# A change to a kernel

A Trainium2 kernel in raw Bass. Each change is traced through the code before it is run; then its result is given, and at the end why.

## The inputs

From the reference program:

~~~python
kernel_name = 'mk_gnn_resnorm_d4_gnn_r8_40c523'
~~~

The reference program's inputs, by name, type and shape:

~~~text
x: float32 [6250, 96]
src: int32 [106250]
dst: int32 [106250]
edge_attr_96: float32 [106250, 96]
edge_weight: float32 [106250]
L0_gnn_Wq: float32 [96, 96]
L0_gnn_bq: float32 [96]
L0_gnn_Wk: float32 [96, 96]
L0_gnn_bk: float32 [96]
L0_gnn_We: float32 [96, 96]
L0_gnn_be: float32 [96]
L0_gnn_Wv: float32 [96, 96]
L0_gnn_bv: float32 [96]
L1_gnn_W_self1: float32 [96, 96]
L1_gnn_W_neigh1: float32 [96, 96]
L1_gnn_W_pool: float32 [96, 96]
L1_gnn_b_pool: float32 [96]
L1_gnn_W_self2: float32 [96, 96]
L1_gnn_W_neigh2: float32 [96, 96]
L1_gnn_g1: float32 [96]
L1_gnn_beta1: float32 [96]
L1_gnn_g2: float32 [96]
L1_gnn_beta2: float32 [96]
L2_gnn_weight: float32 [96, 96]
L2_gnn_bias: float32 [96]
L3_gnn_W: float32 [96, 96]
L3_gnn_bias: float32 [96]
L3_gnn_gamma: float32 [96]
L3_gnn_beta: float32 [96]
~~~

## The kernel

This version passes the check below. Parts that the changes do not touch are left out, as marked.

~~~python
from contextlib import ExitStack
import concourse.bass as bass
from concourse import mybir
P = 128
TQ = 4
QE = TQ * P
GQ = 4
GP = GQ // 2
CT = 4
CN = CT * P
HEADS = 8
RJ = 8
PARTS = 3
LN_EPS = 1e-5
BN_EPS = 1e-5
BN_DIM = 6
ALU = mybir.AluOpType
ACT = mybir.ActivationFunctionType
F32 = mybir.dt.float32
BF16 = mybir.dt.bfloat16
I32 = mybir.dt.int32
AX_X = mybir.AxisListType.X
def node_tiles(n):
    return -(-n // P)
def q_tiles(n):
    return -(-(n + P) // P)
def edge_tiles(e):
    return -(-e // (P * TQ * GQ)) * TQ * GQ
def wait(eng, sem, value):
    if isinstance(value, int) and value <= 0:
        return
    if isinstance(sem, Signal):
        eng.wait_ge(sem.sem, value + sem.base)
    else:
        eng.wait_ge(sem, value)
def counts(done):
    return done.sem if isinstance(done, Signal) else done
class Signal:
    def __init__(self, sem, base):
        self.sem, self.base = sem, base
class Steps:
    def __init__(self, eng, sem, pin):
        self.eng, self.sem, self.n, self.pin = eng, sem, 0, pin
    def did(self, ins):
        ins.then_inc(self.sem, 1)
        self.n += 1
    def settle(self):
        self.eng.wait_ge(self.sem, self.n)
def gnn_kernel(nc, N, E, dims, a):
    F = dims["F"]
    NT, QT, ET = node_tiles(N), q_tiles(N), edge_tiles(E)
    NP, NPQ, EP = NT * P, QT * P, ET * P
    NQ, NG = ET // TQ, ET // TQ // GQ
    NC = -(-NT // CT)
    QC = -(-QT // CT)
    RP = ET // RJ
    D = F // HEADS
    F1 = F + 1
    KV, PAIR = 2 * F, 2 * F
    SC = F + HEADS
    AGG = SC + 1
    ACC = NP + QE
    assert RP <= P and F % 32 == 0 and AGG <= P
    def tiles_of(c, n=NT):
        return range(c * CT, min(n, (c + 1) * CT))
    def upper(c):
        return sum(len(tiles_of(m)) > 2 for m in range(c + 1))
    def valid(c):
        return min(N, (c + 1) * CN) - c * CN
    def ready(c):
        left = N - min(N, (c + 1) * CN)
        return -(-(E - left) // QE) - 1
    TAIL = ready(0) // GQ
    assert TAIL > 14
    def ripe(slot, lag):
        return [c for c in range(NC) if ready(c) + lag == slot]
    ctx = ExitStack()
    with ctx:
        def sb(name, shape, dt=F32):
            return ctx.enter_context(nc.sbuf_tensor(name, shape, dt))
        def sem(name):
            return ctx.enter_context(nc.semaphore(name))
        def sems(name, n):
            return [sem(f"{name}{m}") for m in range(n)]
        def dram(name, shape, dt=F32):
            return nc.dram_tensor(name, shape, dt, kind="Internal").ap()
# ... lines 87 to 93 left out
        deg_row = dram("deg_row", (NT, P))
        ident = sb("ident", [P, P])
        iota_s = sb("iota_s", [P, P])
        iota_col = sb("iota_col", [P, 1])
        ones = sb("ones", [P, P])
# ... lines 99 to 152 left out
        def carve(words):
            nonlocal at
            at += words
            return first_only[:, at - words:at]
# ... lines 157 to 173 left out
        W = RJ * P
        prep = [spare[:, at + m * W:at + (m + 1) * W] for m in range(3)]
        assert at + 3 * W + ET + 2 * NQ <= 2 * NP
        QB = 4
# ... lines 178 to 193 left out
        bank = [ctx.enter_context(nc.psum_tensor(f"bank{n}", [P, 512], F32)) for n in range(8)]
# ... lines 195 to 198 left out
        def quad(b, w):
            return b[:, 0:TQ * w].rearrange("p (j f) -> p j f", j=TQ)
        def over(v, n):
            return v.rearrange("p (t o) -> p t o", o=1).to_broadcast([P, v.shape[-1], n])
        iota_over = iota.rearrange("p (o e) -> p o e", o=1).to_broadcast([P, TQ, P])
        iota_over_hi = bank[7][:, 0:NT].rearrange("p (o e) -> p o e", o=1).to_broadcast([P, TQ, NT])
        made, made_col = sem("made"), sem("made_col")
        ready_v, ready_p = sem("ready_v"), sem("ready_p")
# ... lines 207 to 229 left out
            def __init__(self, n):
                self.n = n
                self.same_done, self.agg_done, self.held, self.copied = (Signal(x, n * NQ) for x in edge_sems)
                self.rows = n * NG * 16 * TQ
# ... lines 234 to 252 left out
        QUERIES = 6
        PREP = 16
        assert QC - QUERIES <= PREP - 8 and NC <= PREP - 2 and PREP % GQ == 0
        def query(q):
            return q + QUERIES if isinstance(q, int) and q + QUERIES < QC else None
        block = ctx.enter_context(nc.Block())
        def rolled(eng, body, parts):
            for lo, hi, _, kind in parts:
                for i in range(lo, hi):
                    body(i, kind)
        PLAIN = [(0, 1, False, True), (1, TAIL, True, True), (TAIL, NG, False, True)]
        FIRST = [(0, PREP // GQ, False, True), (PREP // GQ, TAIL, True, True), (TAIL, NG, False, True)]
        SIDE = NT // GQ
        WITH_SIDE = [(0, 1, False, True), (1, SIDE, True, True), (SIDE, SIDE + 1, False, True),
                     (SIDE + 1, TAIL, True, False), (TAIL, NG, False, False)]
        def side_tile(q, kind):
            return kind and (not isinstance(q, int) or q < NT)
        def static(q):
            return isinstance(q, int)
        NODES = "targets are sorted node numbers, and every node has an edge"
        LATE = NQ - TAIL * GQ - 1
        COUNT = -(-LATE // GQ)
        COUNTED = [(0, COUNT, False, True), (COUNT, TAIL, True, True), (TAIL, NG, False, True)]
        def count_of(q, k):
            if not static(q):
                return [(q, q + LATE, (k + LATE) % 2)]
            if q < LATE:
                return [(q, 2 * q, 0), (NQ - LATE + q, 2 * q + 1, 1)]
            return [(q, q + LATE, (q + LATE) % 2)] if q < NQ - LATE else []
        def chunk(t, c):
            return t[0:F, c * CN:c * CN + len(tiles_of(c)) * P]
        def rows_of(t, c, lo, hi):
            n = len(tiles_of(c))
            return t.rearrange("(t p) w -> p t w", p=P)[:, c * CT:c * CT + n, lo:hi]
        def pair_row(t, g):
            return t.rearrange("(g h) e -> g (h e)", h=2)[bass.ds(g, 1), :]
        def by_row(t):
            return t.rearrange("(p j) e -> p (j e)", j=RJ)
        def load_attr(sp, g, h):
            sp.dma_start(attr[0:F, 2 * h:2 * h + 2, :], a["attr_cols"][:, bass.ds(g * (2 * QE), 2 * QE)]).then_inc(attr_in[h], 16)
        def load_rank(sp, g, h):
            sp.dma_start(rank_row[:, 2 * h:2 * h + 2, :], pair_row(rank_rows, g).to_broadcast([P, 2 * QE])).then_inc(rank_in[h], 16)
        def load_keep(sp, g, h):
            sp.dma_start(keep_row[:, 2 * h:2 * h + 2, :], pair_row(keep_rows, g).to_broadcast([F, 2 * QE])).then_inc(keep_in[h], 16)
        def store_query(sp, c):
            n = len(tiles_of(c, QT))
            wait(sp, q_split, c + 1)
            sp.dma_start(q_table.rearrange("(t p) w -> p t w", p=P)[:, c * CT:c * CT + n, :],
                         q_all[:, c % QB, 0:n, :]).then_inc(q_outs[c % QB], 16)
        def load_windows(sp, q, k):
            if static(q):
                c = min(q, QC - 1)
                wait(sp, q_outs[c % QB], (c // QB + 1) * 16)
            _, first = nc.values_load_multi_w_load_instructions(starts[0:1, bass.ds(q * TQ, TQ)], engines=[sp.engine],
                                                                min_val=0, max_val=NPQ - P, skip_runtime_bounds_check_because=NODES)
            for j in range(TQ):
                sp.dma_start(q_win[:, k, j, :], q_table[bass.ds(first[j], P), :]).then_inc(win_in[k], 16)
        def store_pair(sp, c):
            n = len(tiles_of(c))
            wait(sp, a_x, c + 1)
            sp.dma_start(rows_of(pair_table, c, 0, F), x_nodes[:, c * CT:c * CT + n, :]).then_inc(x_outs[c % 2], 16)
            wait(sp, a_relu, c + 1)
            sp.dma_start(rows_of(pair_table, c, F, PAIR), half[:, c % 2, 0:n, :]).then_inc(relu_outs[c % 2], 16)
        def store_h(sp, c):
            wait(sp, d_table, c + 1)
            sp.dma_start(rows_of(h_table, c, 0, F), half[:, c % 2, 0:len(tiles_of(c)), :]).then_inc(d_outs[c % 2], 16)
        def store_out(sp, c):
            wait(sp, e_table, c + 1)
            n = len(tiles_of(c))
            sp.dma_start(a["out"][:, c * CT:c * CT + n, :], half[:, c % 2, 0:n, :]).then_inc(e_outs[c % 2], 16)
        @block.sync
        def _(sp):
            edges = (0, CN, 4 * CN, 7 * CN, 10 * CN, NPQ)
            def load_x(m):
                sp.dma_start(x_cols[0:F, edges[m]:edges[m + 1]], a["x_cols"][:, edges[m]:edges[m + 1]]).then_inc(x_in[m], 16)
# ... lines 328 to 330 left out
            def load_between(c):
# ... lines 332 to 338 left out
                if c == 3:
                    sp.dma_start(first_b, a["tile_first"].to_broadcast([P, ET])).then_inc(s_cols, 16)
                if c == 4:
                    sp.dma_start(rank_col[:].bitcast(I32), a["dst_cols"]).then_inc(s_cols, 16)
                if c == 5:
                    sp.dma_start(quad_i[:, 0, :], a["quad_first"].to_broadcast([P, NQ])).then_inc(s_quads, 16)
                    sp.dma_start(quad_i[:, 1, :], a["quad_before"].to_broadcast([P, NQ])).then_inc(s_quads, 16)
                if c == 6:
                    wait(sp, ranked, 1)
                    sp.dma_start(by_row(rank_rows), rank_b).then_inc(rows_out, 16)
                    sp.dma_start(beta[:], a["L3_gnn_beta"].rearrange("(o f) -> o f", o=1).to_broadcast([P, F])).then_inc(s_beta, 16)
                if c == 8:
                    wait(sp, ready_v, 5)
# ... lines 352 to 362 left out
            for h in range(GP):
                load_rank(sp, h, h)
            for q in range(GQ):
                store_query(sp, q)
                load_windows(sp, q, q)
            for c in range(GQ, QUERIES):
                store_query(sp, c)
            sp.dma_start(weights[:, 4 * F:11 * F], a["weights"][:, 4 * F:11 * F]).then_inc(s_rows, 16)
            sp.dma_start(bn_par[:], a["columns"]).then_inc(s_rows, 16)
            sp.dma_start(ib_t[:, F:F1], a["L3_gnn_bias"].rearrange("(f o) -> f o", o=1)).then_inc(s_rows, 16)
            sp.dma_start(gamma[:], a["L3_gnn_gamma"].rearrange("(o f) -> o f", o=1).to_broadcast([F1, F])).then_inc(s_rows, 16)
            sp.dma_start(rhs_u[F:F1, 0:F], a["L2_gnn_bias"].rearrange("(o f) -> o f", o=1)).then_inc(s_rows, 16)
            def first_pass(i, kind):
                for h in range(GP):
                    g = i * GP + h
                    if not (static(i) and i == NG - 1):
                        for k in (2 * h, 2 * h + 1):
                            c = query(i * GQ + k if static(i) else i)
                            if c is not None:
                                store_query(sp, c)
                        wait(sp, q_done, g * 2 + 2)
                        load_attr(sp, g + GP, h)
                        load_rank(sp, g + GP, h)
                        for k in (2 * h, 2 * h + 1):
                            load_windows(sp, i * GQ + GQ + k, k)
                        if static(i) and 0 < g < PREP // 2:
                            for c in (2 * g - 2, 2 * g - 1):
                                if c < NC:
                                    here = slice(c * CT, c * CT + len(tiles_of(c)))
                                    sp.dma_start(x_nodes[:, here, :], a["x_nodes"][:, here, :]).then_inc(s_nodes, 16)
                        if static(i) and g == 1:
                            sp.dma_start(rank_last[:].bitcast(I32), a["dst_next"]).then_inc(s_next, 16)
                        if static(i) and g == PREP // 2 - 4:
                            for b in range(QB):
                                wait(sp, q_outs[b], 16 * len(range(b, QC, QB)))
                            sp.dma_start(edge_2, by_row(a["dst_tiles"])).then_inc(s_again, 16)
                            sp.dma_start(prev_i, by_row(a["dst_before"])).then_inc(s_again, 16)
                        if static(i) and g == PREP // 2 - 1:
                            wait(sp, ranked, 2)
                            sp.dma_start(by_row(keep_rows), keep_b).then_inc(keep_out, 16)
                    if static(i):
                        for slot in (2 * g, 2 * g + 1):
                            for c in ripe(slot, 2):
                                store_pair(sp, c)
            rolled(sp, first_pass, FIRST)
            for slot in (NQ, NQ + 1):
                for c in ripe(slot, 2):
                    store_pair(sp, c)
            wait(sp, deg_copied, 1)
            sp.dma_start(deg_row, deg_t[:]).then_inc(deg_out, 16)
            sp.wait_ge(keep_out, 16)
            load_keep(sp, 0, 0)
            load_keep(sp, 1, 1)
            wait(sp, deg_out, 16)
            sp.dma_start(r_wide, deg_row.rearrange("(o t) p -> o (t p)", o=1).to_broadcast([F, NP])).then_inc(deg_in_wide, 16)
            def second_pass(i, kind):
                for h in range(GP):
                    g = i * GP + h
                    if not (static(i) and i == NG - 1):
                        wait(sp, scan_done, g * 2 + 2)
                        load_keep(sp, g + GP, h)
            rolled(sp, second_pass, COUNTED)
            for c in range(NC):
                wait(sp, c_table, c + 1)
                sp.dma_start(rows_of(ci_table, c, 0, F), half[:, c % 2, 0:len(tiles_of(c)), :]).then_inc(c_outs[c % 2], 16)
            sp.dma_start(weight_col[:], a["weight_cols"]).then_inc(s_weight, 16)
            for slot in range(NQ + 2):
                for c in ripe(slot, 2):
                    store_h(sp, c)
            for slot in range(NQ + 3):
                for c in ripe(slot, 3):
                    store_out(sp, c)
            for b in range(2):
                wait(sp, e_outs[b], 16 * len(range(b, NC, 2)))
        def edge_pass_pool(pool, table, width, freed):
            for q in range(NQ):
                k = q % GQ
                wait(pool, freed, q - GQ + 1)
                for j in range(TQ):
                    t = q * TQ + j
                    pool.indirect_dma_start(rows[:, k, j, 0:width], None, table,
                                            bass.IndirectOffsetOnAxis(ap=src_idx[:, t:t + 1], axis=0)).then_inc(rows_in[k], 16)
        @block.gpsimd
        def _(pool):
            pool.memset(ident[:], 0.0).then_inc(made, 1)
            pool.wait_ge(made, 1)
            pool.affine_select(out=ident[:], in_=ident[:], compare_op=ALU.not_equal, fill=1.0, base=0,
                               pattern=[[-1, P]], channel_multiplier=1).then_inc(made, 1)
            pool.iota(iota_s[:], [[1, P]], base=0, channel_multiplier=0, allow_small_or_imprecise_dtypes=True).then_inc(made_col, 1)
            pool.iota(iota_col[:], [[0, 1]], base=0, channel_multiplier=1, allow_small_or_imprecise_dtypes=True).then_inc(made_col, 1)
            pool.wait_ge(made_col, 2)
            for n, (tile, value) in enumerate(((x_cols[F:F1, 4 * CN:NPQ], 1.0), (msg[:, :, :, SC:AGG], 1.0), (acc[:, 3 * CT * KV:ACC], 0.0), (x_turn[F:F1, :], 1.0))):
                wait(pool, ready_p, n)
                pool.memset(tile, value).then_inc(ready_p, 1)
            pool.wait_ge(ready_p, 4)
            pool.wait_ge(s_src, 16)
            for b in range(3):
                wait(pool, kv_outs[b], 16 * len(range(b, NC, 3)))
            edge_pass_pool(pool, kv_table, KV, msg_done)
            for b in range(2):
                wait(pool, x_outs[b], 16 * len(range(b, NC, 2)))
                wait(pool, relu_outs[b], 16 * len(range(b, NC, 2)))
            edge_pass_pool(pool, pair_table, PAIR, passes[1].agg_done)
            for c in range(NC):
                wait(pool, c_both, c + 1)
                pool.tensor_scalar(chunk(acc_max, c), chunk(acc, c), 0.0, -0.99, ALU.min, ALU.mult).then_inc(c_slope, 1)
                wait(pool, c_slope, c + 1)
                pool.tensor_tensor(chunk(acc, c), chunk(acc, c), chunk(acc_max, c), ALU.add).then_inc(c_leak, 1)
            for b in range(2):
                wait(pool, c_outs[b], 16 * len(range(b, NC, 2)))
            edge_pass_pool(pool, ci_table, F, passes[2].agg_done)
            for b in range(2):
                wait(pool, d_outs[b], 16 * len(range(b, NC, 2)))
            edge_pass_pool(pool, h_table, F, passes[3].agg_done)
        @block.tensor
        def _(pe):
            pe.wait_ge(s_kv, 16)
            for c in range(NC):
                for m, lo in enumerate((0, 1, 4, 7, 10)):
                    if c == lo:
                        pe.wait_ge(x_in[m], 16)
                pe.wait_ge(ready_v, 2 if c == 0 else 3)
                if c == 4:
                    pe.wait_ge(ready_p, 1)
                wait(pe, kv_act, c - 1)
                wait(pe, kv_dve, upper(c - 2))
                for m, t in enumerate(tiles_of(c)):
                    mm = pe.matmul(bank[2 * (c % 2) + m // 2][:, (m % 2) * KV:(m % 2 + 1) * KV], x_cols[:, t * P:(t + 1) * P],
                                   w_kv, start=True, stop=True)
                mm.then_inc(kv_mm, 1)
            pe.wait_ge(s_weights, 16)
            def queries(c):
                wait(pe, q_scaled, c - 1)
                for m, t in enumerate(tiles_of(c, QT)):
                    mm = pe.matmul(bank[5 + c % 2][:, m * F:(m + 1) * F], x_cols[:, t * P:(t + 1) * P], w_q, start=True, stop=True)
                mm.then_inc(q_mm, 1)
            for c in range(QUERIES):
                queries(c)
            pe.wait_ge(kv_act, NC)
            pe.wait_ge(kv_dve, upper(NC - 1))
            def turn_weights():
                pe.wait_ge(made, 2)
                pe.wait_ge(prep_done, 1)
                pe.wait_ge(s_rows, 16 * 5)
                pe.wait_ge(s_beta, 16)
                pe.wait_ge(q_scaled, QC)
                pe.transpose(bank[6][0:F, 0:F1], w_2, ident[0:F1, 0:F1])
                pe.matmul(bank[5][0:F, 0:F], center[:], w_3, start=True, stop=True).then_inc(turned_w, 1)
            def fold_weights():
                pe.wait_ge(copied_w, 1)
                pe.matmul(bank[6][0:F1, 0:F], w2_t[:], w3_c[:], start=True, stop=True)
                pe.matmul(bank[6][0:F1, F:2 * F], ib_t[:], center[:], start=True, stop=True).then_inc(prod_w, 1)
            def offsets(q):
                _, at = nc.values_load_multi_w_load_instructions(offs[0:1, bass.ds(q * TQ, TQ)], engines=[pe.engine],
                                                                 min_val=0, max_val=QE - P, skip_runtime_bounds_check_because=NODES)
                return at
            def window(out, nrow, at, left, right):
                for j in range(TQ):
                    here = bass.ds(at[j], P) if j else slice(0, P)
                    mm = pe.matmul(out[0:nrow, here], left(j), right(j), start=(j == 0), stop=(j == TQ - 1), skip_group_check=True)
                return mm
            s0 = passes[0]
            def factors(q, i, k, js):
                if 0 in js:
                    wait(pe, attr_in[k // 2], (i + 1) * 16)
                    wait(pe, msg_done, q - 1)
                    wait(pe, pick_done, q + 1)
                    wait(pe, win_in[k], (i + 1) * 16 * TQ)
                for j in js:
                    pe.matmul(quad(bank[k % 2], F)[:, j, :], attr[:, k, j * P:(j + 1) * P], w_e, start=True, stop=True)
                    for m in range(PARTS):
                        mm = pe.matmul(quad(bank[2 + k % 2], F)[:, j, :], pick[:, k % 2, j * P:(j + 1) * P],
                                       q_win[:, k, j, m * F:(m + 1) * F], start=(m == 0), stop=(m == PARTS - 1))
                if TQ - 1 in js:
                    mm.then_inc(q_done, 1)
            def aggregate0(q, k):
                at = offsets(q)
                wait(pe, same0_ready, q + 1)
                wait(pe, msg_done, q + 1)
                wait(pe, s0.copied, q)
                window(bank[4], AGG, at, lambda j: msg[:, k % 2, j, :], lambda j: same[:, k % 2, j, :]).then_inc(s0.agg_done.sem, 1)
            same0_ready = s0.same_done
            def turn_sums(c):
                wait(pe, s0.copied, ready(c) + 1)
                wait(pe, a_sum, c)
                pe.wait_ge(rhs_done, 1)
                for m, t in enumerate(tiles_of(c)):
                    tr = pe.transpose(bank[5][:, m * AGG:(m + 1) * AGG], acc[0:AGG, t * P:(t + 1) * P], ident[0:AGG, 0:AGG])
                tr.then_inc(a_turned, 1)
            def turn_x(c):
                wait(pe, a_x, c + 1)
                wait(pe, a_relu, c)
                for m, t in enumerate(tiles_of(c)):
                    tr = pe.transpose(bank[6][0:F, m * P:(m + 1) * P], x_nodes[:, t, :], ident[:])
                tr.then_inc(a_turned_x, 1)
            def pool_x(c):
                wait(pe, a_cols, c + 1)
                for m, t in enumerate(tiles_of(c)):
                    mm = pe.matmul(bank[6][:, m * F:(m + 1) * F], x_turn[:, t * P:(t + 1) * P], w_pool, start=True, stop=True)
                mm.then_inc(a_pool, 1)
            pe.wait_ge(offs_done, 2)
            pe.wait_ge(ready_v, 6)
            factors(0, 0, 0, range(TQ))
            def first_pass(i, kind):
                for k in range(GQ):
                    q = i * GQ + k
                    if not (static(q) and q == 0):
                        aggregate0(q - 1, (k - 1) % GQ)
                    sums = ripe(q, 1) if static(q) else []
                    late = ripe(q, 2) if static(q) else []
                    for c in sums:
                        turn_sums(c)
                    more = not (static(q) and q == NQ - 1)
                    ahead = (q + 1, i if k < GQ - 1 else i + 1, (k + 1) % GQ)
                    if more:
                        factors(*ahead, range(2))
                    for c in late:
                        turn_x(c)
                    if more:
                        factors(*ahead, range(2, TQ))
                    for c in late:
                        pool_x(c)
                    if query(q) is not None:
                        queries(query(q))
                    if static(q) and q == QC - QUERIES:
                        turn_weights()
                    if static(q) and q == QC - QUERIES + 1:
                        fold_weights()
            rolled(pe, first_pass, FIRST)
            aggregate0(NQ - 1, GQ - 1)
            for slot in (NQ, NQ + 1):
                for c in ripe(slot, 1):
                    turn_sums(c)
                for c in ripe(slot, 2):
                    turn_x(c)
                    pool_x(c)
            pe.wait_ge(deg_done, 1)
            pe.transpose(bank[5][0:NT, 0:P], r_deg, ident[:]).then_inc(deg_turned, 1)
            s1 = passes[1]
            def turn_rows(q, i, k):
                wait(pe, rows_in[k], s1.rows + (i + 1) * 16 * TQ)
                wait(pe, scan_done, q - 1)
                for j in range(TQ):
                    tr = pe.transpose(bank[k % 2][0:F, j * P:(j + 1) * P], rows[:, k, j, F:PAIR], ident[:])
                tr.then_inc(turn_done, 1)
            def back(q, k):
                wait(pe, scan_done, q + 1)
                wait(pe, peak_done, q)
                for j in range(TQ):
                    mm = pe.matmul(quad(bank[3], F)[:, j, :], scanned[:, k % 2, j * P:(j + 1) * P], w_n2, start=True, stop=True)
                mm.then_inc(back_done, 1)
            def sums(q, k):
                at = offsets(q)
                wait(pe, s1.same_done, q + 1)
                wait(pe, s1.copied, q)
                window(bank[2], F, at, lambda j: rows[:, k, j, 0:F], lambda j: same[:, k % 2, j, :]).then_inc(s1.agg_done.sem, 1)
            def count(q, k):
                for _, n, half_of in count_of(q, k):
                    wait(pe, hot_done, n + 1)
                    for j in range(TQ):
                        mm = pe.matmul(hist, hot_lo[:, half_of, j, :], hot_hi[:, half_of, j, :], start=(static(n) and n == 0 and j == 0),
                                       stop=(static(n) and n == NQ - 1 and j == TQ - 1), skip_group_check=True)
                    mm.then_inc(hist_done, 1)
            def select(q, k):
                at = offsets(q)
                wait(pe, peak_done, q + 1)
                wait(pe, last_done, q + 1)
                wait(pe, max_copied, q)
                window(bank[4], F, at, lambda j: peak[:, j, :], lambda j: last[:, k % 2, j, :]).then_inc(sel_done, 1)
            def norm_first(c):
                here = slice(c * CN, c * CN + len(tiles_of(c)) * P)
                out = bank[5][0:F, 0:len(tiles_of(c)) * P]
                wait(pe, b_mean, c + 1)
                wait(pe, b_copy, 2 * c)
                pe.matmul(out, w_s1, x_turn[0:F, here], start=True, stop=False)
                pe.matmul(out, w_n1, acc[0:F, here], start=False, stop=True).then_inc(b_mm, 1)
            def norm_second(c):
                here = slice(c * CN, c * CN + len(tiles_of(c)) * P)
                out = bank[5][0:F, 0:len(tiles_of(c)) * P]
                wait(pe, max_copied, ready(c) + 1)
                wait(pe, b_copy, 2 * c + 1)
                pe.matmul(out, w_s2, x_turn[0:F, here], start=True, stop=False)
                pe.matmul(out, ident[0:F, 0:F], acc_max[0:F, here], start=False, stop=True).then_inc(b_mm, 1)
            def second_pass(i, kind):
                for k in range(GQ):
                    q = i * GQ + k
                    behind = not (static(q) and q == 0)
                    turn_rows(q, i, k)
                    if behind:
                        back(q - 1, (k - 1) % GQ)
                    if static(q):
                        for c in ripe(q, 2):
                            norm_first(c)
                    sums(q, k)
                    count(q, k)
                    if behind:
                        select(q - 1, (k - 1) % GQ)
                    if static(q):
                        for c in ripe(q, 2):
                            norm_second(c)
            rolled(pe, second_pass, COUNTED)
            back(NQ - 1, GQ - 1)
            select(NQ - 1, GQ - 1)
            for slot in (NQ, NQ + 1):
                for c in ripe(slot, 2):
                    norm_first(c)
                    norm_second(c)
            for c in range(NC):
                wait(pe, c_leak, c + 1)
                wait(pe, c_act, c - 3)
                for m, t in enumerate(tiles_of(c)):
                    tr = pe.transpose(bank[(0, 1, 5, 6)[c % 4]][:, m * F:(m + 1) * F], acc[0:F, t * P:(t + 1) * P], ident[0:F, 0:F])
                tr.then_inc(c_turned, 1)
            def spread(s, q, i, k):
                at = offsets(q)
                wait(pe, s.same_done, q + 1)
                wait(pe, rows_in[k], s.rows + (i + 1) * 16 * TQ)
                wait(pe, s.copied, q - 1)
                window(bank[2 + 2 * (k % 2)], F, at, lambda j: rows[:, k, j, 0:F], lambda j: same[:, k % 2, j, :]).then_inc(s.agg_done.sem, 1)
            pair_of_banks = ((bank[0], bank[1]), (bank[5], bank[6]))
            def products(c, nrow, rhs, freed, done):
                wait(pe, freed, c - 1)
                for m, t in enumerate(tiles_of(c)):
                    mm = pe.matmul(pair_of_banks[c % 2][m // 2][:, (m % 2) * 2 * F:(m % 2 + 1) * 2 * F], acc[0:nrow, t * P:(t + 1) * P],
                                   rhs[:], start=True, stop=True)
                mm.then_inc(done, 1)
            s2 = passes[2]
            pe.wait_ge(ones_row, 1)
            def third_pass(i, kind):
                for k in range(GQ):
                    q = i * GQ + k
                    if side_tile(q, kind):
                        wait(pe, u_x, q + 1)
                        wait(pe, u_done, q)
                        pe.transpose(bank[3][0:F, 0:P], x_two[:, k % 2, :], ident[:]).then_inc(u_turned, 1)
                    if static(q):
                        for c in ripe(q, 1):
                            wait(pe, s2.copied, ready(c) + 1)
                            products(c, F, rhs_4, d_sum, d_mm)
                    spread(s2, q, i, k)
                    if side_tile(q, kind):
                        wait(pe, u_cols, q + 1)
                        pe.matmul(bank[3][:, P:P + 2 * F], x_two_t[:, k % 2, :], rhs_u[:], start=True, stop=True).then_inc(u_mm, 1)
            rolled(pe, third_pass, WITH_SIDE)
            for c in ripe(NQ, 1):
                wait(pe, s2.copied, ready(c) + 1)
                products(c, F, rhs_4, d_sum, d_mm)
            s3 = passes[3]
            pe.wait_ge(ones_row, 2)
            def fourth_pass(i, kind):
                for k in range(GQ):
                    q = i * GQ + k
                    if static(q):
                        for c in ripe(q, 1):
                            wait(pe, s3.copied, ready(c) + 1)
                            products(c, F1, rhs_5, e_sum, e_mm)
                    spread(s3, q, i, k)
            rolled(pe, fourth_pass, PLAIN)
            for c in ripe(NQ, 1):
                wait(pe, s3.copied, ready(c) + 1)
                products(c, F1, rhs_5, e_sum, e_mm)
        @block.scalar
        def _(act):
            for c in range(NC):
                n = min(2, len(tiles_of(c)))
                wait(act, kv_mm, c + 1)
                wait(act, kv_outs[c % 3], c // 3 * 16)
                act.copy(kv_out[:, c % 3, 0:n, :], bank[2 * (c % 2)][:, 0:n * KV].rearrange("p (t w) -> p t w", t=n)).then_inc(kv_act, 1)
            def queries(c):
                n = len(tiles_of(c, QT))
                wait(act, q_mm, c + 1)
                wait(act, q_split, c - 1)
                wait(act, q_outs[c % QB], c // QB * 16)
                src = bank[5 + c % 2][:, 0:n * F].rearrange("p (t w) -> p t w", t=n)
                act.mul(q_full[:, c % 2, 0:n, :], src, float(D) ** -0.5)
                act.mul(q_all[:, c % QB, 0:n, 0:F], src, float(D) ** -0.5).then_inc(q_scaled, 1)
            def middles(c):
                n = len(tiles_of(c, QT))
                wait(act, q_rest, c + 1)
                act.copy(q_all[:, c % QB, 0:n, F:2 * F], q_full[:, c % 2, 0:n, :]).then_inc(q_mid, 1)
            act.wait_ge(rows_out, 16)
            for c in range(QUERIES):
                queries(c)
                if c > 0:
                    middles(c - 1)
            def copy_weights():
                act.wait_ge(turned_w, 1)
                act.copy(w2_t[:], bank[6][0:F, 0:F1])
                act.copy(rhs_u[0:F, F:2 * F], bank[5][0:F, 0:F])
                act.copy(w3_c[:], bank[5][0:F, 0:F]).then_inc(copied_w, 1)
            def copy_folded():
                act.wait_ge(prod_w, 1)
                act.copy(rhs_4[:, F:2 * F], bank[6][0:F, 0:F])
                act.copy(rhs_4[:, 0:F], w_2[0:F, :])
                act.copy(rhs_u[F:F1, F:2 * F], bank[6][F:F1, 0:F])
                act.copy(rhs_5[:, 0:F], bank[6][0:F1, F:2 * F]).then_inc(rhs_done, 1)
            def spread(q, k, dst, nrow, src, part, summed, held, copied):
                first = nc.values_load(starts[0:1, bass.ds(q * TQ, 1)], engines=[act.engine], min_val=0, max_val=N,
                                       skip_runtime_bounds_check_because=NODES)
                wait(act, copied, q)
                act.mul(part[0:nrow, k % 2:k % 2 + 1], dst[0:nrow, bass.ds(first, 1)], cont[0:nrow, bass.ds(q, 1)]).then_inc(counts(held), 1)
                wait(act, summed, q + 1)
                act.copy(dst[0:nrow, bass.ds(first + 1, QE - 1)], src[0:nrow, 1:QE])
                wait(act, held, q + 1)
                act.activation(dst[0:nrow, bass.ds(first, 1)], src[0:nrow, 0:1], ACT.Identity,
                               bias=part[0:nrow, k % 2:k % 2 + 1]).then_inc(counts(copied), 1)
            s0 = passes[0]
            act.wait_ge(s_first, 16)
            act.wait_ge(offs_done, 2)
            act.wait_ge(ready_p, 4)
            act.wait_ge(ready_v, 6)
            def spread0(q, k):
                spread(q, k, acc, AGG, bank[4], part_sum, s0.agg_done, s0.held, s0.copied)
            def root(c, var, done, of=None, out=None):
                n = len(tiles_of(c))
                wait(act, var, c + 1)
                act.activation((dev if out is None else out)[:, c % 2, 0:n], (moments if of is None else of)[:, c % 2, 0:n, 1], ACT.Sqrt,
                               bias=eps[:, 0:1]).then_inc(counts(done), 1)
            def node_x(c):
                wait(act, a_scale, c + 1)
                for m, t in enumerate(tiles_of(c)):
                    ins = act.activation(x_nodes[:, t, :], h_new[:, c % 2, m, :], ACT.Identity,
                                         bias=small[:, c % 2, 1, m:m + 1], scale=small[:, c % 2, 0, m:m + 1])
                ins.then_inc(a_x, 1)
            def node_cols(c):
                n = len(tiles_of(c))
                wait(act, a_turned_x, c + 1)
                act.copy(x_turn[0:F, c * CN:c * CN + n * P], bank[6][0:F, 0:n * P]).then_inc(a_cols, 1)
            def node_relu(c):
                n = len(tiles_of(c))
                wait(act, a_pool, c + 1)
                wait(act, relu_outs[c % 2], c // 2 * 16)
                act.activation(half[:, c % 2, 0:n, :], bank[6][:, 0:n * F].rearrange("p (t w) -> p t w", t=n), ACT.Relu).then_inc(a_relu, 1)
            def nodes1(slot):
                mine = ripe(slot, 2)
                for c in mine:
                    node_x(c)
                for c in ripe(slot, 1):
                    root(c, a_var, a_dev)
                for c in mine:
                    node_cols(c)
                    node_relu(c)
            def first_pass(i, kind):
                for k in range(GQ):
# ... lines 807 to 813 left out
                    if static(q):
                        nodes1(q)
                        if q < QC - QUERIES + 1:
                            middles(q + QUERIES - 1)
                        if query(q) is not None:
                            queries(query(q))
                        if q == QC - QUERIES:
                            copy_weights()
                        if q == QC - QUERIES + 1:
                            copy_folded()
            rolled(act, first_pass, FIRST)
# ... lines 825 to 832 left out
            def peaks(q):
                wait(act, back_done, q + 1)
                wait(act, sel_done, q)
                act.copy(peak, quad(bank[3], F)).then_inc(peak_done, 1)
            def keep_part(c, second):
                wait(act, b_mm, 2 * c + 1 + second)
                act.copy(chunk(acc_max if second else acc, c), bank[5][0:F, 0:len(tiles_of(c)) * P]).then_inc(b_copy, 1)
# ... lines 840 to 867 left out
            def shifted(c):
                act.activation(chunk(acc_max, c), chunk(acc_max, c), ACT.Identity, bias=bn_a[:, 6:7], scale=bn_a[:, 1:2]).then_inc(c_part, 1)
            def table3(c):
                wait(act, c_scale, c + 1)
                wait(act, c_outs[c % 2], c // 2 * 16)
                for m, t in enumerate(tiles_of(c)):
                    ins = act.activation(half[:, c % 2, m, :], x_nodes[:, t, :], ACT.Identity,
                                         bias=small[:, c % 2, 1, m:m + 1], scale=small[:, c % 2, 0, m:m + 1])
                ins.then_inc(c_table, 1)
            AHEAD = 3
# ... lines 878 to 887 left out
            def tile_row(t, q):
                return t[:, bass.ds(q, 1), :].rearrange("p o f -> p (o f)")
            def nodes4(slot):
                for c in ripe(slot, 1):
                    root(c, d_var, d_dev)
                for c in ripe(slot, 2):
                    wait(act, d_scale, c + 1)
                    wait(act, d_outs[c % 2], c // 2 * 16)
                    for m, t in enumerate(tiles_of(c)):
                        ins = act.mul(half[:, c % 2, m, :], xu[:, t, F:2 * F], r_all[:, t:t + 1])
                    ins.then_inc(d_table, 1)
# ... lines 899 to 919 left out
            def nodes5(slot):
                for c in ripe(slot, 3):
                    wait(act, e_scale, c + 1)
                    wait(act, e_outs[c % 2], c // 2 * 16)
                    for m, t in enumerate(tiles_of(c)):
                        ins = act.activation(half[:, c % 2, m, :], h_new[:, c % 2, m, :], ACT.Identity,
                                             bias=small[:, c % 2, 1, m:m + 1], scale=small[:, c % 2, 0, m:m + 1])
                    ins.then_inc(e_table, 1)
                for c in ripe(slot, 1):
                    root(c, e_var, e_dev)
                for c in ripe(slot, 2):
                    root(c, e_var_2, e_dev_2, moments_2, dev_2)
            def fourth_pass(i, kind):
                for k in range(GQ):
                    q = i * GQ + k
                    if side_tile(q, kind):
                        wait(act, v_plus, q + 1)
                        act.activation(tile_row(x_nodes, q), x_plus[:, k % 2, :], ACT.Identity,
                                       bias=s_all[:, bass.ds(q, 1)]).then_inc(v_done, 1)
                    spread(q, k, acc, F, bank[2 + 2 * (k % 2)], part_sum, s3.agg_done, s3.held, s3.copied)
                    if static(q):
                        nodes5(q)
# ... lines 942 to 945 left out
        def _(dve):
# ... lines 947 to 950 left out
            def rest(c):
                n = len(tiles_of(c, QT))
                wait(dve, q_scaled, c + 1)
                dve.tensor_tensor(q_full[:, c % 2, 0:n, :], q_full[:, c % 2, 0:n, :], q_all[:, c % QB, 0:n, 0:F], ALU.subtract).then_inc(q_rest, 1)
            def split(c):
                n = len(tiles_of(c, QT))
                wait(dve, q_mid, c + 1)
                dve.tensor_tensor(q_all[:, c % QB, 0:n, 2 * F:3 * F], q_full[:, c % 2, 0:n, :], q_all[:, c % QB, 0:n, F:2 * F], ALU.subtract).then_inc(q_split, 1)
            def edge_rows():
                dve.wait_ge(s_edges, 16)
                by_tile = edge_i.rearrange("p (j e) -> p j e", j=RJ)
                dve.tensor_tensor(rank_b.rearrange("p (j e) -> p j e", j=RJ), by_tile, by_tile[:, :, 0:1].to_broadcast([RP, RJ, P]),
                                  ALU.subtract).then_inc(ranked, 1)
            def edge_columns():
                dve.wait_ge(s_cols, 32)
                st.did(dve.tensor_tensor(rank_col[:], rank_col[:].bitcast(I32), first_b, ALU.subtract))
                st.settle()
                dve.wait_ge(s_first, 16)
                dve.wait_ge(s_quads, 32)
                by_quad = starts[:].rearrange("o (q t) -> o q t", t=TQ)
                dve.tensor_tensor(offs[:].rearrange("o (q t) -> o q t", t=TQ), by_quad, by_quad[:, :, 0:1].to_broadcast([1, NQ, TQ]),
                                  ALU.subtract).then_inc(offs_done, 1)
                dve.tensor_tensor(cont[:], quad_i[:, 0, :], quad_i[:, 1, :], ALU.is_equal).then_inc(offs_done, 1)
            def constants():
                dve.wait_ge(made, 2)
                dve.wait_ge(made_col, 2)
                dve.wait_ge(s_beta, 16)
                dve.tensor_copy(iota, iota_s[:])
                dve.tensor_copy(beta_row, beta[:])
                dve.tensor_copy(ib_t[:, 0:F], ident[0:F, 0:F])
                dve.tensor_copy(rhs_u[0:F, 0:F], ident[0:F, 0:F])
                st.did(dve.tensor_scalar(center[:], ident[0:F, 0:F], -1.0 / F, None, ALU.add))
                st.settle()
                dve.sem_inc(prep_done, 1)
# ... lines 985 to 1002 left out
            dve.memset(bank[4][:], 0.0).then_inc(ready_v, 1)
            for c in range(QUERIES):
                rest(c)
                if c > 0:
# ... lines 1007 to 1039 left out
            def one_hot(out, base, values, q, n):
                return dve.tensor_tensor(out, base, over(values[:, bass.ds(q * TQ, TQ)], n), ALU.is_equal)
            s0 = passes[0]
            def picks(q, i, k):
                wait(dve, rank_in[k // 2], (i + 1) * 16)
                wait(dve, q_done, q - 1)
                dve.tensor_scalar(pick[:, k % 2, :], rank_row[:, k, :], iota_col[:, 0:1], None, ALU.is_equal).then_inc(pick_done, 1)
            def heads(t):
                return t.rearrange("p j (h d) -> p j h d", h=HEADS)
            def moments_of(c, tiles, done):
                for m in range(len(tiles)):
                    ins = dve.bn_stats(stats[:, c % 2, m, :], tiles[m])
                st.did(ins)
                st.settle()
                for m in range(len(tiles)):
                    ins = dve.bn_aggr(moments[:, c % 2, m, :], stats[:, c % 2, m, :])
                ins.then_inc(counts(done), 1)
            def norm_of(c, root, r, s):
                n = len(tiles_of(c))
                wait(dve, root, c + 1)
                st.did(dve.reciprocal(r, dev[:, c % 2, 0:n]))
                st.settle()
                if s is not None:
                    st.did(dve.scalar_tensor_tensor(out=s, in0=moments[:, c % 2, 0:n, 0], scalar=-1.0, in1=r, op0=ALU.mult, op1=ALU.mult))
                    st.settle()
            def nodes1(c):
# ... lines 1066 to 1076 left out
                st.did(dve.tensor_tensor(heads(turned[:, :, 0:F]), heads(turned[:, :, 0:F]),
                                         z_inv[:, 0:n, :].rearrange("p t (h o) -> p t h o", o=1).to_broadcast([P, n, HEADS, D]), ALU.mult))
                wait(dve, a_x, c - 1)
                st.settle()
# ... lines 1081 to 1084 left out
            def scale1(c):
                n = len(tiles_of(c))
                wait(dve, a_x, c - 1)
                norm_of(c, a_dev, small[:, c % 2, 0, 0:n], small[:, c % 2, 1, 0:n])
                dve.sem_inc(a_scale, 1)
            def first_pass(i, kind):
                for k in range(GQ):
# ... lines 1092 to 1109 left out
                    dve.tensor_tensor(heads(msg[:, k % 2, :, 0:F]), heads(rows[:, k, :, F:KV]),
                                      weight_of[k % 2].rearrange("p j (h o) -> p j h o", o=1).to_broadcast([P, TQ, HEADS, D]),
                                      ALU.mult).then_inc(msg_done, 1)
                    if static(q):
                        if q < QC - QUERIES + 1:
                            split(q + QUERIES - 1)
                        if query(q) is not None:
                            rest(query(q))
                        if PREP - 8 <= q < PREP - 4:
                            ends(q - PREP + 8)
                        if PREP - 4 <= q < PREP:
                            sources(q - PREP + 4)
                        for c in ripe(q, 1):
                            nodes1(c)
# ... lines 1124 to 1139 left out
            def means(c):
                wait(dve, s1.copied, ready(c) + 1)
                wait(dve, deg_in_wide, 16)
                dve.tensor_tensor(chunk(acc, c), chunk(acc, c), chunk(r_wide, c), ALU.mult).then_inc(b_mean, 1)
            def node_stats(c):
                wait(dve, b_copy, 2 * c + 2)
                dve.bn_stats(bn_stat[:, 0, c, :], acc[0:F, c * CN:c * CN + valid(c)])
                dve.bn_stats(bn_stat[:, 1, c, :], acc_max[0:F, c * CN:c * CN + valid(c)]).then_inc(b_stat, 1)
            def hots(q, k):
                for of, n, half_of in count_of(q, k):
                    wait(dve, hist_done, n - 1)
                    one_hot(hot_lo[:, half_of], iota_over, src_lo, of, P)
                    one_hot(hot_hi[:, half_of], iota_over_hi, src_hi, of, NT).then_inc(hot_done, 1)
# ... lines 1153 to 1198 left out
            def scale3(c):
                n = len(tiles_of(c))
                here = slice(c * CT, c * CT + n)
                norm_of(c, c_dev, r_all[:, here], s_all[:, here])
                wait(dve, c_table, c - 1)
                dve.tensor_tensor(small[:, c % 2, 0, 0:n], r_all[:, here], c_out[:, here], ALU.mult)
                dve.tensor_tensor(small[:, c % 2, 1, 0:n], s_all[:, here], c_out[:, here], ALU.mult).then_inc(c_scale, 1)
            def both(c):
                wait(dve, c_part, c + 1)
                dve.scalar_tensor_tensor(out=chunk(acc, c), in0=chunk(acc, c), scalar=bn_a[:, 0:1], in1=chunk(acc_max, c),
                                         op0=ALU.mult, op1=ALU.add).then_inc(c_both, 1)
# ... lines 1210 to 1229 left out
            def nodes4(c):
                tiles = tiles_of(c)
                wait(dve, u_done, NT)
                wait(dve, d_mm, c + 1)
                for m, t in enumerate(tiles):
                    b = (bank[0], bank[1], bank[5], bank[6])[2 * (c % 2) + m // 2][:, (m % 2) * 2 * F:(m % 2 + 1) * 2 * F]
                    ins = dve.scalar_tensor_tensor(out=xu[:, t, :], in0=b, scalar=c_in[:, t:t + 1], in1=xu[:, t, :], op0=ALU.mult, op1=ALU.add)
                st.did(ins)
                st.settle()
                dve.sem_inc(d_sum, 1)
                moments_of(c, [xu[:, t, 0:F] for t in tiles], d_var)
            def scale4(c):
                here = slice(c * CT, c * CT + len(tiles_of(c)))
                norm_of(c, d_dev, r_all[:, here], s_all[:, here])
                dve.sem_inc(d_scale, 1)
            def third_pass(i, kind):
                for k in range(GQ):
                    q = i * GQ + k
                    wait(dve, s2.agg_done, q - 1)
                    one_hot(same[:, k % 2], iota_over, rank_col, q, P).then_inc(s2.same_done.sem, 1)
                    if static(q):
                        for c in ripe(q, 2):
                            scale4(c)
                        for c in ripe(q, 1):
                            nodes4(c)
# ... lines 1255 to 1261 left out
            def centred(c):
                return [(bank[0], bank[1], bank[5], bank[6])[2 * (c % 2) + m // 2][:, (m % 2) * 2 * F:(m % 2 + 1) * 2 * F]
                        for m in range(len(tiles_of(c)))]
            def nodes5(c):
                wait(dve, v_done, NT)
                wait(dve, e_mm, c + 1)
                moments_of(c, [b[:, 0:F] for b in centred(c)], e_var)
# ... lines 1269 to 1285 left out
            def scale5(c):
                n = len(tiles_of(c))
                wait(dve, e_dev_2, c + 1)
                wait(dve, e_table, c - 1)
                st.did(dve.reciprocal(small[:, c % 2, 0, 0:n], dev_2[:, c % 2, 0:n]))
                st.settle()
                dve.scalar_tensor_tensor(out=small[:, c % 2, 1, 0:n], in0=moments_2[:, c % 2, 0:n, 0], scalar=-1.0,
                                         in1=small[:, c % 2, 0, 0:n], op0=ALU.mult, op1=ALU.mult).then_inc(e_scale, 1)
            def nodes5_at(slot):
                for c in ripe(slot, 3):
                    scale5(c)
                for c in ripe(slot, 2):
                    sum5(c)
                for c in ripe(slot, 1):
                    nodes5(c)
            def fourth_pass(i, kind):
                for k in range(GQ):
                    q = i * GQ + k
                    wait(dve, s3.agg_done, q - 1)
                    for j in range(TQ):
                        at = bass.ds(q * TQ + j, 1)
                        ins = dve.tensor_scalar(same[:, k % 2, j, :], iota_s[:], rank_col[:, at], weight_col[:, at], ALU.is_equal, ALU.mult)
                    ins.then_inc(s3.same_done.sem, 1)
                    if side_tile(q, kind):
# ... lines 1310 to 1318 left out
_MATRICES = [('L0_gnn_Wk', 'L0_gnn_bk'), ('L0_gnn_Wv', 'L0_gnn_bv'), ('L0_gnn_Wq', 'L0_gnn_bq'), ('L0_gnn_We', 'L0_gnn_be'),
             ('L1_gnn_W_pool', 'L1_gnn_b_pool'), ('L2_gnn_weight', 'L2_gnn_bias'), ('L1_gnn_W_self1', None),
             ('L1_gnn_W_self2', None), ('L1_gnn_W_neigh1', None), ('L1_gnn_W_neigh2', None), ('L3_gnn_W', None)]
_COLUMNS = ['L1_gnn_g1', 'L1_gnn_g2', 'L1_gnn_beta1', 'L1_gnn_beta2']
_ROWS = ['L2_gnn_bias', 'L3_gnn_bias', 'L3_gnn_gamma', 'L3_gnn_beta']
# ... lines 1324 to 1331 left out
    def padded(v, rows, value):
        out = np.full((rows,) + v.shape[1:], value, v.dtype)
        out[:v.shape[0]] = v
        return out
    xp = padded(x, qt * P, 0)
    dp = padded(dst, et * P, n)
    before = np.full((et * P,), -1, dst.dtype)
    before[1:] = dp[:-1]
    after = np.full((et * P,), -1, dst.dtype)
# ... lines 1341 to 1360 left out
def kernel(**inputs):
    import concourse.bacc as _bacc
    from concourse.bass_utils import run_bass_kernel_spmd as _run
    nc = _bacc.Bacc("TRN2", target_bir_lowering=False, num_devices=1)
    n, e, f, arrays = laid_out(inputs)
    args = {name: nc.dram_tensor("in_" + name, v.shape, mybir.dt.from_np(v.dtype), kind="ExternalInput").ap()
            for name, v in arrays.items()}
    nt = node_tiles(n)
    args["out"] = nc.dram_tensor("out", (P, nt, f), F32, kind="ExternalOutput").ap()
    gnn_kernel(nc, n, e, {"F": f}, args)
    got = _run(nc, [{"in_" + name: v for name, v in arrays.items()}], core_ids=[0]).results[0]["out"]
    return got.transpose(1, 0, 2).reshape(nt * P, f)[:n]
~~~

## The check

Each version is built for the chip and then run in the instruction-level simulator with its race detector on. The run must end, and the outputs must be finite and agree with the reference within bounds. A version can fail by a data race, a semaphore race, a deadlock, NaN or inf, wrong values, a read of memory that it has not written, or a refusal by the build. The simulator fills memory that was never written with NaN and refuses most reads of bytes that still belong to an earlier tile.

## Change 1, to the kernel above

~~~diff
--- before.py
+++ after.py
@@ -560,6 +560,11 @@
                 for m, t in enumerate(tiles_of(c)):
                     mm = pe.matmul(bank[6][:, m * F:(m + 1) * F], x_turn[:, t * P:(t + 1) * P], w_pool, start=True, stop=True)
                 mm.then_inc(a_pool, 1)
+            def keep_busy(q):
+                if q == PREP:
+                    pe.wait_ge(rhs_done, 1)
+                if PREP <= q < ready(0):
+                    pe.matmul(bank[6][:], ident[:], iota_s.rearrange("p (o e) -> p o e", o=1).to_broadcast([P, TQ, P]), start=True, stop=True)
             pe.wait_ge(offs_done, 2)
             pe.wait_ge(ready_v, 6)
             factors(0, 0, 0, range(TQ))
@@ -588,6 +593,7 @@
                         turn_weights()
                     if static(q) and q == QC - QUERIES + 1:
                         fold_weights()
+                    keep_busy(q)
             rolled(pe, first_pass, FIRST)
             aggregate0(NQ - 1, GQ - 1)
             for slot in (NQ, NQ + 1):
~~~

### Trace

1. Hunk 1 defines `keep_busy(q)`. At q == PREP it waits `rhs_done` ≥ 1. For PREP ≤ q < ready(0) it issues a PE matmul into all of bank[6] (512 fp32 columns), stationary `ident[:]`, moving `iota_s` broadcast to [P, TQ, P]. Hunk 2 calls it as the last act of each trip of PE's `first_pass`.

2. Which q reach it? `rolled` is a Python loop, so q is always an int. PREP = 16, and `assert TAIL > 14` with TAIL = ready(0)//4 gives ready(0) ≥ 60. Trips 0 to 15 add nothing, trip 16 waits and then issues, a middle trip such as 40 only issues, trip ready(0)-1 is the last, and trip ready(0) issues nothing.

3. Does an earlier user of bank[6] still read it? `queries(c)` writes `bank[5 + c % 2]` while q + 6 < QC. The assert `QC - QUERIES <= PREP - 8` puts the last at q ≤ 7, `turn_weights` at q ≤ 8 and `fold_weights` at q ≤ 9. ACT's readers are the two `act.mul` of queries, `copy_weights`, then `copy_folded`, whose final copy reads `bank[6][0:F1, F:2 * F]` and carries `.then_inc(rhs_done, 1)`. ScalarE's queue is strict FIFO, and this copy is the last printed bank[6] reader before slot 16. The wait at q = 16 precedes the first new write, so write-after-read closes there.

4. Is that wait satisfiable? `rhs_done` comes from ACT slot QC-5 ≤ 9. It needs `prod_w`, which PE issued at its trip ≤ 9, and `copied_w` before it. PE at trip 16 has already issued aggregate0(15) and factors(17). The wait inside factors(17), `msg_done` ≥ 16, is the old one; nothing ACT needs for its slot 9 lies behind PE's trip-16 wait. No cycle appears. The value 1 is the one `turn_sums` also awaits, and `copy_folded` runs once, so the semaphore meaning is unchanged.

5. Does a later user collide? The next writer of bank[6] is `turn_x(c)` at slot ready(c)+2. ready(c) grows with c, since `left` shrinks, so the first is slot ready(0)+2, two trips after the last new matmul. Per the Trainium skill's TensorE page, matmuls start and complete in program order, so the PE writes are ordered. ACT's `node_cols` waits `a_turned_x`, which is carried by a later transpose and therefore covers the earlier dummies too. `turn_x` then overwrites, and `pool_x` uses start=True.

6. Can something persistent live in bank[6] columns that queries did not touch? `turn_x` already fills 4·128 = 512 columns there on partitions 0 to F-1, and `pool_x` fills the lower 4F columns on all 128. Lines 195-198 (where `iota`, `hist` and similar names may be placed) are left out, as is part of DVE's `first_pass`, `ends` and `sources`. `iota_over_hi` shows bank[7] holding iota. `hist` gets its first start=True matmul in the second pass, so leftover data and has_written bits do not feed it.

7. Who writes the operands before the first dummy? `ident` is finished at `made` 2, awaited in `turn_weights` (trip ≤ 8). `iota_s` is written by Pool's iota with `made_col`. PE has no direct wait on `made_col`, so is the read ordered? DVE's `constants` does `dve.wait_ge(made_col, 2)`, then later `dve.sem_inc(prep_done, 1)`, and PE's `turn_weights` does `pe.wait_ge(prep_done, 1)`. The chain closes it. Later printed uses of `iota_s` only read it.

8. Is the instruction legal? Contraction 128, stationary 128x128, moving 4·128 = 512 fp32, output 512 fp32 = 2048 bytes, one bank. Both operands are fp32 in SBUF from partition 0, and the zero step is in a free dimension of a read. The output is [P, 512] against a moving shape [P, 4, 128]; element counts agree. `iota_s.rearrange` is called on a tensor handle, where other printed lines write `starts[:].rearrange`; the Trainium skill does not say whether the builder objects to either form. This stays a residual risk, not a finding.

9. Does the wait order DVE against bank[6]? Printed DVE code touches bank[6] only in passes three and four (`nodes4`, `centred`), far later. No semaphore count changes, since the dummies increment nothing.

10. Forecast: the riskiest new access is the first write to bank[6] at q = 16 against ACT's `copy_folded`, closed by `pe.wait_ge(rhs_done, 1)`. The dummy values are overwritten before any printed read. No fault was found beyond the small doubt over the builder's acceptance of the operand form, so a pass is expected.

Verdict before the run: it passes the check (chance of passing: 82 in 100).

### Result

The version passed the check. It also gave the right result on a Trainium2 chip.

## Why change 1 passed

A near version failed with a data race:

~~~text
PsumBankConflict: PSUM bank conflict (core 0): PE WRITE(bank6) and the earlier Activation READ(bank6) both use PSUM bank 6, partitions 0-31, and nothing orders them: the earlier instruction is Activation instruction #101 and engine PE is only synchronized with Activation instructions through #97.
Prior Instruction I-56004 : ACT TensorCopy out=[dt.float32@rhs_5_set:[[192, 97], [1, 96]]] in=[dt.float32@bank6_set+96:[[512, 97], [1, 96]]]  update:S[rhs_done]++1
[cut]
~~~

From that version to this one:

~~~diff
--- before.py
+++ after.py
@@ -562,5 +562,7 @@
                 mm.then_inc(a_pool, 1)
             def keep_busy(q):
-                if QC - QUERIES + 2 <= q < ready(0):
+                if q == PREP:
+                    pe.wait_ge(rhs_done, 1)
+                if PREP <= q < ready(0):
                     pe.matmul(bank[6][:], ident[:], iota_s.rearrange("p (o e) -> p o e", o=1).to_broadcast([P, TQ, P]), start=True, stop=True)
             pe.wait_ge(offs_done, 2)
~~~

The new matmul writes all 512 columns of bank[6] while ScalarE may still be reading folded weights from it. The last printed reader before the dummies is `act.copy(rhs_5[:, 0:F], bank[6][0:F1, F:2 * F]).then_inc(rhs_done, 1)`. PE itself issues `fold_weights()` at q = QC - QUERIES + 1.

The near version started the dummies at `QC - QUERIES + 2`, one trip later, with no wait on that copy. Its message names this pair: PE WRITE(bank6) against the Activation read of `bank6_set+96` on 97 partitions, which updates `rhs_done`. PE was synchronized only through Activation #97, and the read is #101. That the checker demands an order per PSUM bank comes from the message; the Trainium skill's PSUM page likewise asks for semaphore guards by bank and quadrant.

Here `if q == PREP: pe.wait_ge(rhs_done, 1)` stands before the first dummy and orders it directly after that copy. ScalarE is strict FIFO by the skill, and the increment sits on the copy, so the earlier bank[6] reads are covered too. The diff also moves the start to PREP, and that alone may already give an order (not run): in trip 16 `aggregate0(15)` waits for `s0.copied` ≥ 15, a ScalarE increment that should come after slot 9, though the calls of `spread0` are not printed. In the near version the same wait asks only for QC - QUERIES + 1, which the message shows to be too early.

Afterwards the bank is free until `turn_x`, whose start=True writes come later on the same engine.

The trace in hindsight. The forecast was right. Steps 3 and 4 decided it: `rhs_done` covers the last bank[6] copy, and it is reached at ScalarE slot 9 or earlier, so the wait at q = 16 can be met.

Step 5 is false in "two trips after the last new matmul": the last is at ready(0) - 1 and `turn_x` comes at ready(0) + 2, which is three trips. The order it argues for still holds.

The result settles step 8's doubt: the build accepts `iota_s.rearrange` on the handle and the broadcast operand. Step 6 left open what the unprinted lines place in bank[6]; the pass in the simulator and the right result on the chip show no harm there. Step 7's chain relies on `constants`, whose call is not printed.

To carry over. When filler matmuls are added into a PSUM bank that another engine reads, find the last reader before them and check that PE is ordered after that read, for instance by a wait on a semaphore carried by that read or by a later compute instruction of the same engine; starting some trips later helps only if a wait on the way covers that read.
